# A change to a kernel

A Trainium2 kernel in Tile. Each change is traced through the code before it is run; then its result is given, and at the end why.

## The inputs

From the reference program:

~~~python
kernel_name = 'mk_recurrent_d2_jaxref_r8_5a699d'
~~~

The reference program's inputs, by name, type and shape:

~~~text
L0_attn_x: float32 [1, 1024, 256]
L0_attn_wq: float32 [256, 256]
L0_attn_wk: float32 [256, 64]
L0_attn_wv: float32 [256, 64]
L0_attn_wo: float32 [256, 256]
L0_ffn_gate: float32 [256, 32]
L0_ffn_gate_up_proj: float32 [32, 256, 192]
L0_ffn_down_proj: float32 [32, 96, 256]
L1_attn_W_qkv: float32 [256, 8192]
L1_attn_W_z: float32 [256, 4096]
L1_attn_W_b: float32 [256, 32]
L1_attn_W_a: float32 [256, 32]
L1_attn_conv_w: float32 [8192, 4]
L1_attn_dt_bias: float32 [32]
L1_attn_A_log: float32 [32]
L1_attn_norm_w: float32 [128]
L1_attn_W_out: float32 [4096, 256]
L1_ffn_Wr: float32 [256, 8]
L1_ffn_Wg: float32 [8, 256, 176]
L1_ffn_Wu: float32 [8, 256, 176]
L1_ffn_Wd: float32 [8, 176, 256]
~~~

## The kernel

This version passes the check below. Parts that the changes do not touch are left out, as marked.

~~~python
from contextlib import ExitStack
import concourse.bass as bass
import concourse.tile as tile
from concourse import mybir
from concourse.masks import make_identity
from concourse._compat import with_exitstack
F32 = mybir.dt.float32
FR = mybir.dt.float32r
BF = mybir.dt.bfloat16
AF = mybir.ActivationFunctionType
ALU = mybir.AluOpType
AX = mybir.AxisListType
PSUM = bass.MemoryType.PSUM
# ... lines 14 to 16 left out
T, D = 1024, 256
NT = T // 128
KT = D // 128
# ... lines 20 to 23 left out
def pool_copy(nc, out, in_):
    n = 1
    for s in in_.shape[1:]:
        n *= s
    nc.gpsimd.affine_select(out, in_, [[0, n]], ALU.is_ge, 0.0, base=1, channel_multiplier=0)
def split_weights(nc, pool, tag, shape, loads, bufs=None, raw_bufs=None):
# ... lines 30 to 32 left out
    for sel, src in loads:
# ... lines 34 to 52 left out
def layer_norm(nc, c, pool, x, xn):
    st = pool.tile([128, NT, 6], F32, tag="lnst", name="lnst")
    mv = pool.tile([128, NT, 2], F32, tag="lnmv", name="lnmv")
    rs = pool.tile([128, NT], F32, tag="lnrs", name="lnrs")
# ... lines 57 to 90 left out
class Blocks:
    def __init__(self, nc, dram, name, NE, K, per=1):
        self.nc, self.NE, self.K = nc, NE, K
# ... lines 94 to 100 left out
    def plan(self, keep, pool, p, w):
        nc, NE, K, NB = self.nc, self.NE, self.K, self.n
        I32 = mybir.dt.int32
        def tile(name, shape, dt=F32):
            return pool.tile(shape, dt, tag="pl" + name, name="pl" + name)
        self.wk = keep.tile([128, NT, K], F32, name="wk")
        self.to = keep.tile([128, NT, K], I32, name="to")
        self.of = keep.tile([128, NT, K], I32, name="of")
        self.expert = keep.tile([NB, 1], I32, name="expert")
        before = tile("before", [128, 128], BF)
        nc.gpsimd.memset(before, 1.0)
        nc.gpsimd.affine_select(before, before, [[1, 128]], ALU.is_gt, 0.0, base=0, channel_multiplier=-1)
# ... lines 113 to 138 left out
        slot = tile("slot", [128, NT, NE])
# ... lines 140 to 177 left out
def l0_block(ctx, tc, c, x_d, wq, wk, wv, wo, gate, gup, dproj, x1, dbg=None):
    nc = tc.nc
    NH, NKV, HD = 32, 8, 8
    INTER, NE = 96, 32
    SC = 1.0 / (HD ** 0.5)
    const = ctx.enter_context(tc.tile_pool(name="l0c", bufs=1))
    small = ctx.enter_context(tc.tile_pool(name="l0s", bufs=2))
    qp = const.tile([128, NT, 256], F32, name="qp")
    kp = const.tile([128, NT, 64], F32, name="kp")
# ... lines 187 to 202 left out
    with tc.tile_pool(name="l0a", bufs=1) as pa, tc.tile_pool(name="l0ap", bufs=2, space=PSUM) as pp:
# ... lines 204 to 215 left out
        wh, wl = split_weights(nc, pa, "wqkv", [128, KT, NW], loads)
# ... lines 217 to 236 left out
    pS = loop.enter_context(tc.tile_pool(name="pS", bufs=3, space=PSUM))
# ... lines 238 to 240 left out
    fh = loop.enter_context(tc.tile_pool(name="fh", bufs=2))
    at = loop.enter_context(tc.tile_pool(name="at", bufs=2))
    pl = loop.enter_context(tc.tile_pool(name="pl", bufs=1))
    def experts():
        xb, gw, dw, xT, h, hT = [{} for _ in range(6)]
# ... lines 246 to 256 left out
        def turn_x(b):
# ... lines 258 to 261 left out
            xT[b] = fh.tile([128, 2, KT, 128], F32, tag="xT", name="xT")
# ... lines 263 to 310 left out
    def two_banks(name):
        return pS.tile([128, 2, 512], F32, tag="p", name=name)
    def tr(dst, src, half=None):
# ... lines 314 to 318 left out
    def row_max(g):
# ... lines 320 to 325 left out
        qs = qp[:, :, 32 * g : 32 * g + 32].rearrange("p t (h d) -> p t h d", d=8)
# ... lines 327 to 342 left out
        for half in range(2):
# ... lines 344 to 367 left out
    def attend():
# ... lines 369 to 373 left out
        def turn(g, qb, av):
            asb = at.tile([128, 512], F32, tag="asb", name="asb")
            nc.scalar.copy(asb, av)
            yield
            p = two_banks("py")[:, 0, :].rearrange("p (a b c) -> p a b c", a=4, b=4)
            for j in range(4):
                nc.tensor.transpose(p[:, j, :, :].rearrange("p a b -> p (a b)"), asb[:, 128 * j : 128 * j + 128], c.ident)
            rd = at.tile([128, 4, 4], F32, tag="rd", name="rd")
            nc.vector.reciprocal(rd, p[:, :, :, 8])
            nc.vector.tensor_tensor(ytok[:, 4 * qb : 4 * qb + 4, 32 * g : 32 * g + 32].rearrange("p t (h d) -> p t h d", d=8),
                                    p[:, :, :, 0:8], rd[:, :, :, None].to_broadcast([128, 4, 4, 8]), ALU.mult)
            yield
# ... lines 386 to 395 left out
        for g in range(NKV):
            for qb in range(2):
# ... lines 398 to 400 left out
                for kt in range(nk):
# ... lines 402 to 404 left out
                    for h0 in (0, 2):
                        p = two_banks("p2")
                        diag = kt >= 4 * qb
                        for h in (h0, h0 + 1):
                            nc.tensor.matmul(p[:, h - h0, :n], kz[:, h, 128 * kt : 128 * kt + 128], q2[:, 512 * qb + o : 512 * qb + 512],
# ... lines 410 to 414 left out
                        nc.scalar.activation(e[:, :, :n], p[:, :, :n], AF.Exp, scale=SC)
                        es.append(e)
                        yield
                    finish()
                    late.append(((lambda a=(av, g, nk, kt, o, es): value(*a)), (g, qb, av) if kt == nk - 1 else None))
                    yield
        for _ in range(3):
            finish()
            yield
    ready = {}
    def row_maxima():
        for g in range(NKV):
            yield from row_max(g)
    streams = {"M": row_maxima(), "A": attend(), "F": experts()}
    def run(order):
        for s in order:
            with ExitStack() as st:
                if s in L0PRIO:
                    st.enter_context(tc.high_priority(offset=L0PRIO[s]))
                next(streams[s], None)
    with tc.manual_schedule(engines={mybir.EngineType.PE, mybir.EngineType.SP}):
        run("M" * 13)
# ... lines 437 to 439 left out
        for u in range(steps):
# ... lines 441 to 446 left out
            run("A" + "M" * (m // 2) + "F" * (f // 2) + "A" + "M" * (m - m // 2) + "A" + "F" * (f - f // 2))
        run("MAF" * 60)
    loop.close()
    tail = ctx.enter_context(tc.tile_pool(name="tail", bufs=1))
    pT = ctx.enter_context(tc.tile_pool(name="pT", bufs=2, space=PSUM))
    yh = tail.tile([128, KT, T], FR, name="yh")
    yl = tail.tile([128, KT, T], FR, name="yl")
    transpose_split(nc, c, pT, "pt", ytok, yh, yl)
    for t in range(NT):
        ts = slice(128 * t, 128 * t + 128)
        pf = fo[:, t, :]
        pss = pT.tile([128, D], F32, tag="pss", name="pss")
        for k in range(KT):
            mm3(nc, pss, (yh[:, k, ts], yl[:, k, ts]), (woh[0][:, k, :], woh[1][:, k, :]), k == 0, k == KT - 1)
        th = tail.tile([128, D], F32, tag="gt", name="gt", bufs=2)
        nc.scalar.activation(th, pf, AF.Tanh, scale=0.5)
# ... lines 463 to 467 left out
def setup_consts(nc, pool):
    c = Ctx()
    c.ident = pool.tile([128, 128], F32, name="ident")
    make_identity(nc, c.ident)
    c.identb = pool.tile([128, 128], BF, name="identb")
    nc.vector.tensor_copy(c.identb, c.ident)
    c.upper = pool.tile([128, 128], BF, name="upper")
# ... lines 475 to 496 stand in the diff
    NE, INTER = 8, 176
    NG = NK // 2
    const = ctx.enter_context(tc.tile_pool(name="l1c", bufs=1))
    dram = ctx.enter_context(tc.tile_pool(name="l1d", bufs=1, space=bass.MemoryType.DRAM))
    tiny = ctx.enter_context(tc.tile_pool(name="l1t", bufs=2))
    xnh = const.tile([128, KT, T], FR, name="xnh")
    xnl = const.tile([128, KT, T], FR, name="xnl")
# ... lines 504 to 508 left out
    tri_l = const.tile([128, 128], FR, name="tri_l")
    nc.gpsimd.memset(f32(tri_l), 1.0)
    nc.gpsimd.affine_select(tri_l, f32(tri_l), [[-1, 128]], ALU.is_gt, 0.0, base=0, channel_multiplier=1)
    cw = const.tile([128, 64, 4], F32, name="cw")
# ... lines 513 to 520 stand in the diff
    eR = const.tile([128, NT, NV], F32, name="eR")
    eC = const.tile([128, NT, NV], F32, name="eC")
    wpool = ctx.enter_context(tc.tile_pool(name="w", bufs=2))
    kp = ctx.enter_context(tc.tile_pool(name="k", bufs=1))
    qp = ctx.enter_context(tc.tile_pool(name="q", bufs=1))
    yp = ctx.enter_context(tc.tile_pool(name="y", bufs=1))
    vp = ctx.enter_context(tc.tile_pool(name="v", bufs=NB["v"]))
    pools = {"C": ctx.enter_context(tc.tile_pool(name="pC", bufs=PBUFS["C"], space=PSUM))}
    qss = const.tile([128, NK, NT], F32, name="qss")
    turn = {}
    def ps(name, shape):
        ks = PS[name]
        turn[name] = turn.get(name, -1) + 1
        k = ks[turn[name] % len(ks)]
        return pools[k].tile(shape, F32, tag="p" + k, name=name)
    win = [None, [], []]
    silus = []
    def do_silus():
        while silus:
            d = silus.pop(0)
            table("silu", nc.scalar.activation(d, d, AF.Silu))
    def table(kind, ins):
        if not WINDOWS:
            return
        if kind != win[0]:
            win[0], win[1], win[2] = kind, win[2], []
        for before in win[1]:
            tc.add_manual_dep(ins.ins, before.name, mybir.DependencyInfo(mybir.DependencyClass.NoSync, mybir.DependencyReason.DATA),
                              reason="table sets")
        win[2].append(ins.ins)
    def load_w(src, cols):
        return split_weights(nc, wpool, "w", [128, KT, 256], [(lambda t: t, src[:, cols].rearrange("(k p) n -> p k n", p=128))],
                             bufs=NB["w"], raw_bufs=NB["wr"])
    def project(p, w, j, tsl):
# ... lines 555 to 606 stand in the diff
            b = rc.tile([128, 4, 128], FR, tag="b", name="b", bufs=NB["b"])
            nc.gpsimd.affine_select(b, f32(gs)[:, cc, g, i, :, None].to_broadcast([128, 4, 128]), [[0, 4], [1, 128]], ALU.is_ge, 0.0,
                                    base=0, channel_multiplier=-1)
            nc.tensor.matmul(p, tri_l, b.rearrange("p a b -> p (a b)"), start=(i == 0), stop=(i == 1))
        d = rc.tile([128, 4, 128], F32, tag="d", name="d", bufs=NB["d"])
        table("exp", nc.scalar.activation(d.rearrange("p a b -> p (a b)"), p, AF.Exp))
        return d
    def pre(g, G):
        G.m = [mp.tile([128, 16, 128], F32, tag="m", name="m") for _ in range(2)]
        G.cf = cf = rc.tile([128, NT, 4], F32, tag="cf", name="cf")
        G.kn = kn = rc.tile([128, NT, 2], F32, tag="kn", name="kn")
# ... lines 618 to 623 stand in the diff
            p = ps("pkk", [128, 2, 128])
            for j in range(2):
                k = G.k[j][cc // 4][:, ch]
                nc.tensor.matmul(p[:, j, :], k, k, start=True, stop=True)
            for j in range(2):
                junk = rc.tile([128, 128], BF, tag="junk", name="junk")
                nc.vector.tensor_tensor_reduce(junk, p[:, j, :], c.ident, 1.0, 1e-6, ALU.mult, ALU.add, accum_out=kss[:, cc, j : j + 1])
            nc.vector.reciprocal(rk[:, cc], kss[:, cc])
# ... lines 632 to 649 stand in the diff
        Ad = Adt[:, 0:1024].rearrange("p (a b) -> p a b", b=32)
        Ab = bt.tile([128, 32, 32], F32, tag="b1", name="Ab")
        X = bt.tile([128, 32, 32], F32, tag="b2", name="X")
        tmp = Adt[:, 1024:1296]
        for h in range(2):
            for i in range(4):
                s = slice(32 * i, 32 * i + 32)
                pool_copy(nc, Ad[s, 16 * h : 16 * h + 16], G.m[h][s, :, s])
        nc.vector.transpose(Ab.rearrange("p s t -> p t s"), Ad.rearrange("p u t -> p t u"))
        nc.gpsimd.memset(X, 0.0)
        nc.gpsimd.memset(X.rearrange("p a b -> p (a b)")[:, 0:1024:33], 1.0)
        for j in range(31):
            n, m = 31 - j, j + 1
            t = tmp[:, 0 : n * m].rearrange("p (a b) -> p a b", b=m)
# ... lines 664 to 788 stand in the diff
                nc.vector.tensor_copy(o, pm)
# ... lines 790 to 795 stand in the diff
            n = c1 - c0
            rs = rc.tile([128, 2, 2, n], F32, tag="rs", name="rs")
            qe = rc.tile([128, 2, n], F32, tag="qe", name="qe")
            nc.vector.tensor_scalar(qe, qss[:, 2 * g : 2 * g + 2, c0:c1], 1.28e-4, 1.28e-10, ALU.mult, ALU.add)
            for j in range(2):
                nc.vector.scalar_tensor_tensor(rs[:, j], G.oss[:, j, :, c0:c1], 1.0 / 128, qe[:, j, None, :].to_broadcast([128, 2, n]),
                                               ALU.mult, ALU.add)
            rf = rs.rearrange("p j a b -> p (j a b)")
            rsqrt(nc, tiny, rf, rf, 4 * n)
            for j in range(2):
                h0 = 4 * g + 2 * j
                wzj = load_w(wz, slice(128 * h0, 128 * h0 + 256))
# ... lines 808 to 841 stand in the diff
            p = ps("pout", [128, 512])
            for i in range(2):
                nc.tensor.matmul(p, wol[:, i, dsl], yh[:, i, :], start=(i == 0), stop=False)
                nc.tensor.matmul(p, woh[:, i, dsl], yh[:, i, :], start=False, stop=False)
# ... lines 846 to 856 stand in the diff
            yield from ffn_blocks(b0, b0 + cnt)
            b0 += cnt
    def ffn_blocks(b0, b1):
        HF = INTER // 2
        hold = mp.tile([128, 2, 1024], F32, tag="m", name="fin")
        dws = vp.tile([128, 2, 512], F32, tag="v", name="fdw")
        xb, gw, dw, xT, h, hT = [{} for _ in range(6)]
        def load(b):
            i = b % 2
            xb[b] = hold[:, i, 0:256]
            gw[b] = hold[:, i, 256 : 256 + 4 * INTER].rearrange("p (k g f) -> p k g f", k=KT, g=2)
# ... lines 868 to 870 left out
            for i, w in enumerate((wg, wu)):
                nc.sync.dma_start(gw[b][:, :, i, :], w[bass.ds(e, 1), :, :].rearrange("o (k p) f -> p (o k) f", p=128))
            nc.sync.dma_start(dw[b], wd[bass.ds(e, 1), :, :].rearrange("o (k p) d -> p (o k) d", p=HF))
        def up(b):
            p = ps("pxt", [128, 512])
            for k in range(KT):
                nc.tensor.transpose(p[:, 128 * k : 128 * k + 128], xb[b][:, 128 * k : 128 * k + 128], c.ident)
            gz = yp.tile([128, 512], F32, tag="gz", name="fgz", bufs=NB["gz"])
            xT = gz[:, 0:256].rearrange("p (k t) -> p k t", k=KT)
            h[b] = gz[:, 256 : 256 + INTER]
            nc.scalar.copy(gz[:, 0:256], p[:, 0:256])
            p = ps("pg", [128, 512])
            for k in range(KT):
                nc.tensor.matmul(p[:, 0 : 2 * INTER], xT[:, k, :], gw[b][:, k].rearrange("p g f -> p (g f)"), start=(k == 0), stop=(k == KT - 1))
            g, u = p[:, 0:INTER], p[:, INTER : 2 * INTER]
            nc.scalar.activation(h[b], g, AF.Tanh, scale=0.5)
            nc.vector.scalar_tensor_tensor(h[b], h[b], 1.0, g, ALU.add, ALU.mult)
            nc.vector.tensor_tensor(h[b], h[b], u, ALU.mult)
        def down(b):
            p = ps("pht", [128, 512])
            for k in range(2):
                nc.tensor.transpose(p[0:HF, 128 * k : 128 * k + 128], h[b][:, HF * k : HF * k + HF], c.ident)
            tag = ("yh", "yl")[b % 2]
            hy = yp.tile([128, 512], F32, tag=tag, name="fhy", bufs=NB[tag])
            nc.scalar.copy(hy[0:HF, 0:256], p[0:HF, 0:256])
            p = ps("pd", [128, 512])
            for k in range(2):
                nc.tensor.matmul(p[:, 0:D], hy[0:HF, 128 * k : 128 * k + 128], dw[b][:, k, :], start=(k == 0), stop=(k == 1))
            nc.scalar.copy(hy[:, 256:512], p[:, 0:D])
            nc.sync.dma_start(moe.ys[128 * b : 128 * b + 128, :], hy[:, 256:512])
# ... lines 901 to 906 stand in the diff
            yield
    Gs = [Group() for _ in range(NG)]
    for G in Gs:
        G.d = {}
# ... lines 911 to 935 stand in the diff
        nc.gpsimd.affine_select(tri_u, tri_u, [[1, 128]], ALU.is_ge, 0.0, base=0, channel_multiplier=-1)
        chosen = pa.tile([128, NT, NE], F32, name="chosen")
        ones = pa.tile([128, 128], F32, name="ones")
# ... lines 939 to 950 left out
        nc.sync.dma_start(dt, dtb.rearrange("(o n) -> o n", o=1).to_broadcast([128, NV]))
        nc.sync.dma_start(ea, alog.rearrange("(o n) -> o n", o=1).to_broadcast([128, NV]))
        nc.scalar.activation(ea, ea, AF.Exp)
        loads = []
        for off, (w, n) in zip((0, 32, 64), ((wb, 32), (wa, 32), (wr, 8))):
            loads.append((lambda t, o=off, n=n: t[:, :, o : o + n], w.rearrange("(k p) n -> p k n", p=128)))
        wh, wl = split_weights(nc, pa, "wba", [128, KT, 72], loads)
# ... lines 958 to 964 stand in the diff
                for i in range(4):
                    ts = slice(128 * (4 * h + i), 128 * (4 * h + i) + 128)
                    for k in range(KT):
                        mm3(nc, p[:, i, :], (xnh[:, k, ts], xnl[:, k, ts]), (wh[:, k, :], wl[:, k, :]), k == 0, k == KT - 1)
                nc.scalar.copy(ba[:, 4 * h : 4 * h + 4, :], p)
            nc.vector.tensor_scalar(beta, ba[:, :, 0:32], -87.0, None, ALU.max)
            nc.scalar.activation(beta, beta, AF.Exp, scale=-1.0)
            nc.vector.tensor_scalar(beta, beta, 1.0, None, ALU.add)
            nc.vector.reciprocal(beta, beta)
            nc.vector.tensor_tensor(t0, ba[:, :, 32:64], dt[:, None, :].to_broadcast([128, NT, NV]), ALU.add)
# ... lines 975 to 985 left out
            nc.vector.scalar_tensor_tensor(g, g, -1.0, ea[:, None, :].to_broadcast([128, NT, NV]), ALU.mult, ALU.mult)
# ... lines 987 to 990 left out
            for m, e in ((tri_u, eG), (f32(tri_l), eR), (ones, eC)):
# ... lines 992 to 997 left out
    mp = ctx.enter_context(tc.tile_pool(name="m", bufs=NB["m"]))
    bt = ctx.enter_context(tc.tile_pool(name="bt", bufs=NB["bt"]))
    rc = ctx.enter_context(tc.tile_pool(name="rc", bufs=2))
    for k in "RB":
        pools[k] = ctx.enter_context(tc.tile_pool(name="p" + k, bufs=PBUFS[k], space=PSUM))
    for t in range(NT):
# ... lines 1004 to 1013 stand in the diff
            tag = ("kd", "bv")[k]
            y = rc.tile([128, D], F32, tag=tag, name="yg", bufs=NB[tag])
            moe.gather(t, k, y)
            if k:
                nc.vector.scalar_tensor_tensor(fo[:, t, :], y, moe.wk[:, t, k : k + 1], fo[:, t, :], ALU.mult, ALU.add)
            else:
                nc.scalar.activation(fo[:, t, :], y, AF.Copy, scale=moe.wk[:, t, 0:1])
    sT = mp.tile([128, 2, T], F32, tag="m", name="sT")
    for hf in range(2):
        nc.sync.dma_start(sT[:, :, 512 * hf : 512 * hf + 512], sTd[hf].rearrange("d p t -> p d t"))
    for t in range(NT):
        ts = slice(128 * t, 128 * t + 128)
        xr = rc.tile([128, D], F32, tag="kd", name="xr", bufs=NB["kd"])
        th = rc.tile([128, D], F32, tag="bv", name="th2", bufs=NB["bv"])
        nc.sync.dma_start(xr, x1d[ts, :])
        pf = ps("pfs", [128, D])
        for dd in range(2):
            dsl = slice(128 * dd, 128 * dd + 128)
            nc.tensor.transpose(pf[:, dsl], sT[:, dd, ts], c.ident)
        nc.scalar.activation(th, fo[:, t, :], AF.Silu)
# ... lines 1034 to 1037 left out
def tile_recurrent(
    ctx, tc,
    x, wq, wk, wv, wo, gate, gup, dproj,
    wqkv, wz, wb, wa, convw, dtb, alog, normw, wout, wr, wg, wu, wd,
    out,
):
    nc = tc.nc
    c = setup_consts(nc, ctx.enter_context(tc.tile_pool(name="cst", bufs=1)))
    with ExitStack() as hold:
        xp = hold.enter_context(tc.tile_pool(name="xp", bufs=1, side="right"))
        x1 = xp.tile([128, NT, D], F32, name="x1")
        with ExitStack() as s:
            l0_block(s, tc, c, x[0], wq, wk, wv, wo, gate, gup, dproj, x1)
        with ExitStack() as s:
            l1_block(s, tc, c, x1, wqkv, wz, wb, wa, convw, dtb, alog, normw, wout, wr, wg, wu, wd, out[0], hold.close)
# ... lines 1053 to 1057 left out
def kernel(**inputs):
# ... lines 1059 to 1061 left out
    from concourse import mybir as _mybir
    from concourse.bass_utils import run_bass_kernel_spmd as _run
    nc = _bacc.Bacc("TRN2", target_bir_lowering=False, num_devices=1)
    arrays, args = {}, []
    for name in _INS:
        a = _np.ascontiguousarray(inputs[name])
        arrays[f"in_{name}_dram"] = a
        args.append(nc.dram_tensor(f"in_{name}_dram", a.shape, _mybir.dt.from_np(a.dtype), kind="ExternalInput").ap())
    for i, (shape, dtype) in enumerate(_OUTS):
        dt = _mybir.dt.from_np(_np.dtype(dtype))
        args.append(nc.dram_tensor(f"out_{i}_dram", shape, dt, kind="ExternalOutput").ap())
# ... lines 1073 to 1077 left out
~~~

## The check

Each version is built for the chip and then run in the instruction-level simulator with its race detector on. The run must end, and the outputs must be finite and agree with the reference within bounds. A version can fail by a data race, a semaphore race, a deadlock, NaN or inf, wrong values, a read of memory that it has not written, or a refusal by the build. The simulator fills memory that was never written with NaN and refuses most reads of bytes that still belong to an earlier tile. Tile gives a tile its slot at its first write; tiles of one tag take their slots in the order in which the code first writes them, while other ready work may be reordered; a deadlock over slots is found when the kernel is built.

## Change 1, to the kernel above

~~~diff
--- before.py
+++ after.py
@@ -475,22 +475,17 @@
     nc.gpsimd.memset(c.upper, 0.0)
     nc.gpsimd.affine_select(c.upper, c.upper, [[1, 128]], ALU.is_ge, -1e30, base=0, channel_multiplier=-1)
     return c
-ZT = True
 PBUFS = {'C': 3, 'R': 3, 'B': 2}
 PS = {'pc': 'C', 'pxt': 'C', 'pg': 'C', 'pht': 'C', 'pe': 'B', 'pkk': 'B', 'pm': 'B', 'pm2': 'B', 'pm3': 'B', 'pkq': 'R', 'pt': 'R', 'pk': 'R', 'pw': 'R', 'ps': 'R', 'pmw': 'R', 'pz': 'C', 'pto': 'C', 'pout': 'C', 'pd': 'C', 'pfs': 'R'}
-OLAG = 4
-PRIO = {'P': 3000, 'U': 200, 'K': -1000}
-AB = 'DVE'
-RC = (0, 1000, 1000)
 WINDOWS = True
 FSEG = (12, 11)
-NB = {'k0': 4, 'k1': 4, 'q0': 2, 'q1': 3, 'v': 8, 'm': 4, 'b': 3, 'd': 13, 'yh': 1, 'yl': 1, 'gz': 2, 'w': 3, 'S': 3, 'kd': 4, 'bv': 3, 'W': 1, 'bt': 1, 'tmp': 1, 'wr': 1, 'st': 1, 'ct': 1}
-OR, KD, SP = 'Pool', 'ACT', True
+NB = {'k0': 4, 'k1': 4, 'q0': 2, 'q1': 3, 'v': 8, 'm': 4, 'b': 3, 'd': 13, 'yh': 1, 'yl': 1, 'gz': 2, 'w': 3, 'S': 3, 'kd': 4, 'bv': 4, 'wr': 1, 'st': 1, 'bt': 1}
 GPRIO = 2000
-EARLY = 'KK'
-START = 'UPPPPPPPPPPPPVVVVQQUPPPPKKFFFFFFFFFFFFU'
-STEP = 'OPPPPRPROPOPRPVRVPOURPVRPRPPKKQPPRPQVU'
-LAST = 'RROORRFFROOFFRFFRFFRFFR'
+RPRIO = 200
+START = (("P", 8, 0, 0.3), ("V", 8, 0.02, 0.45), ("Q", 4, 0.2, 0.5), ("U", 1, 0.55, 0.55), ("X", 32, 0.3, 0.6), ("I", 12, 0.65, 1.0), ("F", 24, 0.32, 1.0))
+STEP = (("R", 72, 0, 1), ("K", 5, 0, 0.12), ("U", 1, 0.13, 0.13), ("O", 24, 0, 0.45), ("P", 8, 0.12, 0.45), ("X", 32, 0.45, 0.74), ("V", 8, 0.3, 0.82),
+        ("Q", 3, 0.55, 0.8), ("U", 1, 0.85, 0.85), ("I", 12, 0.75, 1.0))
+LAST = (("R", 72, 0, 1), ("K", 1, 0, 0.1), ("U", 1, 0.12, 0.12), ("O", 24, 0, 0.45), ("O", 12, 0.6, 1.0), ("F", 22, 0.1, 1.0), ("O", 12, 1.0, 1.4))
 def l1_block(ctx, tc, c, x1, wqkv, wz, wb, wa, convw, dtb, alog, normw, wout, wr, wg, wu, wd, out, x1_done=lambda: None):
     nc = tc.nc
     NV, NK = 32, 16
@@ -513,8 +508,7 @@
     nc.sync.dma_start(cw, convw.rearrange("(n p) k -> p n k", p=128))
     nw = const.tile([128, 1], F32, name="nw")
     nc.sync.dma_start(nw, normw.rearrange("(p o) -> p o", o=1))
-    if ZT:
-        nc.vector.tensor_scalar(nw, nw, 0.5, None, ALU.mult)
+    nc.vector.tensor_scalar(nw, nw, 0.5, None, ALU.mult)
     beta = const.tile([128, NT, NV], F32, name="beta")
     gs = const.tile([128, NT, NG, 2, 4], FR, name="gs")
     eG = const.tile([128, NT, NV], F32, name="eG")
@@ -555,52 +549,61 @@
         js = slice(128 * j, 128 * j + 128)
         for k in range(KT):
             mm3(nc, p, (w[0][:, k, js], w[1][:, k, js]), (xnh[:, k, tsl], xnl[:, k, tsl]), k == 0, k == KT - 1)
-    def conv_tile(w, j, n, dst):
-        for h, d in enumerate(dst):
-            p = ps("pc", [128, 512])
-            project(p, w, j, slice(512 * h, 512 * h + 512))
-            if h:
-                nc.scalar.activation(d[:, 3:512], p[:, 3:512], AF.Copy, scale=cw[:, n, 3:4])
-                nc.vector.scalar_tensor_tensor(d[:, 0:3], p[:, 0:3], cw[:, n, 3:4], last, ALU.mult, ALU.add)
-            else:
-                nc.scalar.activation(d, p, AF.Copy, scale=cw[:, n, 3:4])
-            for i in (2, 1, 0):
-                o = 3 - i
-                nc.vector.scalar_tensor_tensor(d[:, o:512], p[:, 0 : 512 - o], cw[:, n, i : i + 1], d[:, o:512], ALU.mult, ALU.add)
-            if not h:
-                last = tiny.tile([128, 3], F32, tag="last", name="last")
-                nc.vector.tensor_scalar(last, p[:, 509:512], cw[:, n, 0:1], None, ALU.mult)
-                for i in (1, 2):
-                    nc.vector.scalar_tensor_tensor(last[:, 0 : 3 - i], p[:, 509 + i : 512], cw[:, n, i : i + 1], last[:, 0 : 3 - i], ALU.mult, ALU.add)
-        silus.extend(dst)
-        if not WINDOWS:
-            do_silus()
+    lasts = {}
+    def conv_half(w, j, n, h, d):
+        p = ps("pc", [128, 512])
+        project(p, w, j, slice(512 * h, 512 * h + 512))
+        if h:
+            nc.scalar.activation(d[:, 3:512], p[:, 3:512], AF.Copy, scale=cw[:, n, 3:4])
+            nc.vector.scalar_tensor_tensor(d[:, 0:3], p[:, 0:3], cw[:, n, 3:4], lasts.pop(n), ALU.mult, ALU.add)
+        else:
+            nc.scalar.activation(d, p, AF.Copy, scale=cw[:, n, 3:4])
+        for i in (2, 1, 0):
+            o = 3 - i
+            nc.vector.scalar_tensor_tensor(d[:, o:512], p[:, 0 : 512 - o], cw[:, n, i : i + 1], d[:, o:512], ALU.mult, ALU.add)
+        if not h:
+            last = lasts[n] = tiny.tile([128, 3], F32, tag="last", name="last", bufs=6)
+            nc.vector.tensor_scalar(last, p[:, 509:512], cw[:, n, 0:1], None, ALU.mult)
+            for i in (1, 2):
+                nc.vector.scalar_tensor_tensor(last[:, 0 : 3 - i], p[:, 509 + i : 512], cw[:, n, i : i + 1], last[:, 0 : 3 - i], ALU.mult, ALU.add)
+        silus.append(d)
     class Group:
         pass
-    def halves(pool, tag, b0, b1):
-        return [pool.tile([128, 512], F32, tag=tag + str(h), name=tag, bufs=b) for h, b in enumerate((b0, b1))]
+    def half(pool, tag, h):
+        return pool.tile([128, 512], F32, tag=tag + str(h), name=tag, bufs=NB[tag + str(h)])
+    def late_q(g, G):
+        if G.q[1][1] is None:
+            w = load_w(wqkv, slice(256 * g, 256 * g + 256))
+            G.q[1][1] = half(qp, "q", 1)
+            conv_half(w, 1, 2 * g + 1, 1, G.q[1][1])
     def proj_k(g, G):
-        G.k = []
+        G.k = [[None, None], [None, None]]
         w = load_w(wqkv, slice(2048 + 256 * g, 2048 + 256 * g + 256))
-        for j in range(2):
-            G.k.append(halves(kp, "k", NB["k0"], NB["k1"]))
-            conv_tile(w, j, 16 + 2 * g + j, G.k[j])
-            yield
+        for h in range(2):
+            for j in range(2):
+                G.k[j][h] = half(kp, "k", h)
+                conv_half(w, j, 16 + 2 * g + j, h, G.k[j][h])
+                yield
+        if g:
+            late_q(g - 1, Gs[g - 1])
+        yield
     def proj_q(g, G):
-        G.q = []
+        G.q = [[None, None], [None, None]]
         w = load_w(wqkv, slice(256 * g, 256 * g + 256))
         for j in range(2):
-            G.q.append(halves(qp, "q", NB["q0"], NB["q1"]))
-            conv_tile(w, j, 2 * g + j, G.q[j])
-            yield
+            for h in range(2 - (g > 0 and j)):
+                G.q[j][h] = half(qp, "q", h)
+                conv_half(w, j, 2 * g + j, h, G.q[j][h])
+                yield
     def proj_v(g, G):
         G.v = []
         for j in range(2):
             w = load_w(wqkv, slice(4096 + 512 * g + 256 * j, 4096 + 512 * g + 256 * j + 256))
             G.v.append([vp.tile([128, 2, 512], F32, tag="v", name="v") for _ in range(2)])
             for i in range(2):
-                conv_tile(w, i, 32 + 4 * g + 2 * j + i, [v[:, i, :] for v in G.v[j]])
-                yield
+                for h in range(2):
+                    conv_half(w, i, 32 + 4 * g + 2 * j + i, h, G.v[j][h][:, i, :])
+                    yield
     def decay(g, cc):
         p = ps("pe", [128, 512])
         for i in range(2):
@@ -618,6 +621,7 @@
         hs = slice(4 * g, 4 * g + 4)
         kss = rc.tile([128, NT, 2], F32, tag="kss", name="kss")
         rk = rc.tile([128, NT, 2], F32, tag="rk", name="rk")
+        G.kss, G.rk = kss, rk
         for cc in range(NT):
             ch = slice(128 * (cc % 4), 128 * (cc % 4) + 128)
             G.d[cc] = d = decay(g, cc)
@@ -632,18 +636,12 @@
             nc.vector.scalar_tensor_tensor(cf[:, cc].rearrange("p (a b) -> p a b", b=2), beta[:, cc, hs].rearrange("p (a b) -> p a b", b=2),
                                            -1.0, rk[:, cc, :, None].to_broadcast([128, 2, 2]), ALU.mult, ALU.mult)
             m4 = G.m[cc // 4][:, 4 * (cc % 4) : 4 * (cc % 4) + 4, :]
-            if AB == "DVE":
-                for u in range(4):
-                    nc.vector.scalar_tensor_tensor(m4[:, u], p[:, u // 2, :], cf[:, cc, u : u + 1], d[:, u, :], ALU.mult, ALU.mult)
-            elif AB == "Pool":
-                for u in range(4):
-                    nc.scalar.activation(m4[:, u], p[:, u // 2, :], AF.Copy, scale=cf[:, cc, u : u + 1])
-                nc.gpsimd.tensor_tensor(m4, m4, d, ALU.mult)
-            else:
-                nc.vector.tensor_tensor(m4.rearrange("p (a b) t -> p a b t", b=2), p[:, :, None, :].to_broadcast([128, 2, 2, 128]), d.rearrange("p (a b) t -> p a b t", b=2), ALU.mult)
-                nc.gpsimd.tensor_tensor(m4, m4, cf[:, cc, :, None].to_broadcast([128, 4, 128]), ALU.mult)
+            for u in range(4):
+                nc.vector.scalar_tensor_tensor(m4[:, u], p[:, u // 2, :], cf[:, cc, u : u + 1], d[:, u, :], ALU.mult, ALU.mult)
             nc.gpsimd.affine_select(d, d, [[0, 4], [1, 128]], ALU.is_ge, 0.0, base=0, channel_multiplier=-1)
             yield
+    def solve(g, G):
+        kss, rk, kn = G.kss, G.rk, G.kn
         rsqrt(nc, tiny, rk.rearrange("p a b -> p (a b)"), kss.rearrange("p a b -> p (a b)"), 2 * NT)
         nc.vector.scalar_tensor_tensor(kn, kss, -1.0, rk, ALU.mult, ALU.mult)
         Adt = bt.tile([128, 2048], F32, tag="b0", name="Ad")
@@ -664,125 +662,138 @@
             nc.vector.tensor_tensor(t, Ab[:, j, j + 1 : 32, None].to_broadcast([128, n, m]),
                                     X[:, j, None, 0:m].to_broadcast([128, n, m]), ALU.mult)
             nc.vector.tensor_tensor(X[:, j + 1 : 32, 0:m], X[:, j + 1 : 32, 0:m], t, ALU.add)
-            if j % 8 == 7:
-                yield
+            yield
         Un = bt.tile([128, 32, 64], F32, tag="b0", name="Un")
         Ut = bt.tile([128, 32, 32], F32, tag="b1", name="Ut")
         nc.vector.transpose(Un[:, :, 0:32].rearrange("p u j -> p j u"), X.rearrange("p i j -> p j i"))
         nc.vector.transpose(Ut.rearrange("p u i -> p i u"), X)
         nc.gpsimd.memset(Un[0:32, :, 32:64], 0.0)
         pool_copy(nc, Un[32:64, :, 32:64], Un[32:64, :, 0:32])
+        G.Un, G.Ut = Un, Ut
         yield
+    def inverse(g, G):
         P = bt.tile([128, 32, 32], F32, tag="b2", name="P")
-        for h in range(2):
-            us = slice(16 * h, 16 * h + 16)
-            M = G.m[h]
-            for i in range(4):
-                s = slice(32 * i, 32 * i + 32)
-                pool_copy(nc, M[s, :, s], Ut[s, us])
-            nc.gpsimd.memset(M[32:64, :, 0:32], 0.0)
-            nc.gpsimd.memset(M[96:128, :, 64:96], 0.0)
-            nc.gpsimd.memset(M[64:128, :, 0:64], 0.0)
-            p = ps("pm", [128, 16, 32])
-            for u in range(16):
-                uu = 16 * h + u
-                nc.tensor.matmul(p[32:64, u, :], M[0:32, u, 32:64], Un[0:32, uu, 0:32], start=True, stop=True, tile_position=(0, 32))
-                nc.tensor.matmul(p[96:128, u, :], M[64:96, u, 96:128], Un[64:96, uu, 0:32], start=True, stop=True, tile_position=(64, 96))
-            nc.scalar.copy(P[32:64, us, :], p[32:64])
-            nc.scalar.copy(P[96:128, us, :], p[96:128])
-            p = ps("pm", [128, 16, 32])
-            for u in range(16):
-                uu = 16 * h + u
-                nc.tensor.matmul(p[0:32, u, :], P[32:64, uu, :], Ut[32:64, uu, :], start=True, stop=True, tile_position=(32, 0))
-                nc.tensor.matmul(p[32:64, u, :], Ut[32:64, uu, :], P[32:64, uu, :], start=True, stop=True, tile_position=(32, 32))
-                nc.tensor.matmul(p[64:96, u, :], P[96:128, uu, :], Ut[96:128, uu, :], start=True, stop=True, tile_position=(96, 64))
-            nc.scalar.copy(M[0:32, :, 32:64], p[0:32])
-            nc.scalar.copy(Un[32:64, us, 0:32], p[32:64])
-            nc.scalar.copy(M[64:96, :, 96:128], p[64:96])
-            yield
-            for q in range(2):
-                qs = slice(8 * q, 8 * q + 8)
-                p = ps("pm2", [128, 8, 64])
-                P2 = P[64:128, us].rearrange("p (a b) c -> p a (b c)", b=2)
-                for u in range(8):
-                    uu = 8 * q + u
-                    nc.tensor.matmul(p[64:128, u, :], M[0:64, uu, 64:128], Un[0:64, 16 * h + uu, :], start=True, stop=True, tile_position=(0, 64))
-                nc.scalar.copy(P2, p[64:128])
-                p = ps("pm3", [64, 8, 64])
-                for u in range(8):
-                    uu = 8 * q + u
-                    nc.tensor.matmul(p[:, u, :], P2[:, u, :], M[64:128, uu, 64:128], start=True, stop=True, tile_position=(64, 0))
-                nc.scalar.copy(M[0:64, qs, 64:128], p)
-            yield
-    def rec(g, G, cc):
+        turns = [inverse_half(G, h, P) for h in range(2)]
+        for _ in range(6):
+            for t in turns:
+                next(t)
+                yield
+    def inverse_half(G, h, P):
+        Un, Ut = G.Un, G.Ut
+        us = slice(16 * h, 16 * h + 16)
+        M = G.m[h]
+        for i in range(4):
+            s = slice(32 * i, 32 * i + 32)
+            pool_copy(nc, M[s, :, s], Ut[s, us])
+        nc.gpsimd.memset(M[32:64, :, 0:32], 0.0)
+        nc.gpsimd.memset(M[96:128, :, 64:96], 0.0)
+        nc.gpsimd.memset(M[64:128, :, 0:64], 0.0)
+        p = ps("pm", [128, 16, 32])
+        for u in range(16):
+            uu = 16 * h + u
+            nc.tensor.matmul(p[32:64, u, :], M[0:32, u, 32:64], Un[0:32, uu, 0:32], start=True, stop=True, tile_position=(0, 32))
+            nc.tensor.matmul(p[96:128, u, :], M[64:96, u, 96:128], Un[64:96, uu, 0:32], start=True, stop=True, tile_position=(64, 96))
+        nc.scalar.copy(P[32:64, us, :], p[32:64])
+        nc.scalar.copy(P[96:128, us, :], p[96:128])
+        yield
+        p = ps("pm", [128, 16, 32])
+        for u in range(16):
+            uu = 16 * h + u
+            nc.tensor.matmul(p[0:32, u, :], P[32:64, uu, :], Ut[32:64, uu, :], start=True, stop=True, tile_position=(32, 0))
+            nc.tensor.matmul(p[32:64, u, :], Ut[32:64, uu, :], P[32:64, uu, :], start=True, stop=True, tile_position=(32, 32))
+            nc.tensor.matmul(p[64:96, u, :], P[96:128, uu, :], Ut[96:128, uu, :], start=True, stop=True, tile_position=(96, 64))
+        nc.scalar.copy(M[0:32, :, 32:64], p[0:32])
+        nc.scalar.copy(Un[32:64, us, 0:32], p[32:64])
+        nc.scalar.copy(M[64:96, :, 96:128], p[64:96])
+        yield
+        for q in range(2):
+            qs = slice(8 * q, 8 * q + 8)
+            p = ps("pm2", [128, 8, 64])
+            P2 = P[64:128, us].rearrange("p (a b) c -> p a (b c)", b=2)
+            for u in range(8):
+                uu = 8 * q + u
+                nc.tensor.matmul(p[64:128, u, :], M[0:64, uu, 64:128], Un[0:64, 16 * h + uu, :], start=True, stop=True, tile_position=(0, 64))
+            nc.scalar.copy(P2, p[64:128])
+            yield
+            p = ps("pm3", [64, 8, 64])
+            for u in range(8):
+                uu = 8 * q + u
+                nc.tensor.matmul(p[:, u, :], P2[:, u, :], M[64:128, uu, 64:128], start=True, stop=True, tile_position=(64, 0))
+            nc.scalar.copy(M[0:64, qs, 64:128], p)
+            yield
+    def recs(g, G):
+        G.S = [None, None]
+        G.oss = rc.tile([128, 2, 2, NT], F32, tag="oss", name="oss")
         hs = slice(4 * g, 4 * g + 4)
-        ch = slice(128 * (cc % 4), 128 * (cc % 4) + 128)
-        M, cf = G.m[cc // 4], G.cf
-        mt = G.d[cc]
-        p = ps("pkq", [128, 2, 128])
-        for j in range(2):
-            nc.tensor.matmul(p[:, j, :], G.k[j][cc // 4][:, ch], G.q[j][cc // 4][:, ch], start=True, stop=True)
-        m4 = mt.rearrange("p (a b) t -> p a b t", b=2)
-        nc.vector.tensor_tensor(m4, p[:, :, None, :].to_broadcast([128, 2, 2, 128]), m4, ALU.mult)
-        for j in range(2):
-            kh = 2 * g + j
-            kc, qc = G.k[j][cc // 4][:, ch], G.q[j][cc // 4][:, ch]
-            vc = G.v[j][cc // 4][:, :, ch]
+        st = {}
+        def chan(cc):
+            return cc // 4, slice(128 * (cc % 4), 128 * (cc % 4) + 128)
+        def scores(cc):
+            hf, ch = chan(cc)
+            p = ps("pkq", [128, 2, 128])
+            for j in range(2):
+                nc.tensor.matmul(p[:, j, :], G.k[j][hf][:, ch], G.q[j][hf][:, ch], start=True, stop=True)
+            m4 = G.d[cc].rearrange("p (a b) t -> p a b t", b=2)
+            nc.vector.tensor_tensor(m4, p[:, :, None, :].to_broadcast([128, 2, 2, 128]), m4, ALU.mult)
+        def turn(cc, j):
+            hf, ch = chan(cc)
             h0 = 4 * g + 2 * j
+            v, q = G.v[j][hf][:, :, ch], G.q[j][hf][:, ch]
             pt = ps("pt", [128, 4, 128])
-            for i, src in enumerate((kc, vc[:, 0, :], vc[:, 1, :], qc)):
+            for i, src in enumerate((G.k[j][hf][:, ch], v[:, 0, :], v[:, 1, :], q)):
                 nc.tensor.transpose(pt[:, i, :], src, c.ident)
             kd = rc.tile([128, 2, 128], F32, tag="kd", name="kd", bufs=NB["kd"])
             bv = rc.tile([128, 2, 128], F32, tag="bv", name="bv", bufs=NB["bv"])
-            W = rc.tile([128, 2, 128], F32, tag="W", name="W", bufs=NB["W"])
-            if KD == "DVE":
-                nc.vector.tensor_tensor(kd, pt[:, 0:1, :].to_broadcast([128, 2, 128]),
-                                        eR[:, cc, h0 : h0 + 2, None].to_broadcast([128, 2, 128]), ALU.mult)
-            for i in range(2):
-                if KD == "ACT":
-                    nc.scalar.activation(kd[:, i, :], pt[:, 0, :], AF.Copy, scale=eR[:, cc, h0 + i : h0 + i + 1])
             nc.scalar.activation(bv, pt[:, 1:3, :], AF.Copy, scale=G.kn[:, cc, j : j + 1])
+            for i in range(2):
+                nc.scalar.activation(kd[:, i, :], pt[:, 0, :], AF.Copy, scale=eR[:, cc, h0 + i : h0 + i + 1])
             sq = rc.tile([128, 128], BF, tag="sq", name="sq")
-            nc.scalar.activation(sq, pt[:, 3, :], AF.Square, accum_out=qss[:, kh, cc : cc + 1])
-            S = G.S[j] if cc else None
-            if cc:
-                pk = ps("pk", [128, 2, 2, 128])
-                Sf = S.rearrange("p a b -> p (a b)")
-                with tc.high_priority(offset=RC[0]):
-                    nc.tensor.matmul(pk[:, 0], kc, Sf, start=True, stop=True)
-                    for i in range(2):
-                        nc.vector.scalar_tensor_tensor(bv[:, i, :], pk[:, 0, i, :], eG[:, cc, h0 + i : h0 + i + 1], bv[:, i, :],
-                                                       ALU.mult, ALU.add)
-                nc.tensor.matmul(pk[:, 1], qc, Sf, start=True, stop=True)
+            nc.scalar.activation(sq, pt[:, 3, :], AF.Square, accum_out=qss[:, 2 * g + j, cc : cc + 1])
+            st[cc, j] = kd, bv
+        def state(cc, j):
+            hf, ch = chan(cc)
+            h0 = 4 * g + 2 * j
+            v = G.v[j][hf][:, :, ch]
+            kd, bv = st[cc, j]
+            if not cc:
+                return
+            pk = ps("pk", [128, 2, 2, 128])
+            Sf = G.S[j].rearrange("p a b -> p (a b)")
+            nc.tensor.matmul(pk[:, 0], G.k[j][hf][:, ch], Sf, start=True, stop=True)
+            with tc.high_priority(offset=RPRIO):
                 for i in range(2):
-                    nc.scalar.activation(vc[:, i, :], pk[:, 1, i, :], AF.Copy, scale=eG[:, cc, h0 + i : h0 + i + 1])
-            with tc.high_priority(offset=RC[1]):
-                pw = ps("pw", [128, 2, 2, 128])
+                    nc.vector.scalar_tensor_tensor(bv[:, i, :], pk[:, 0, i, :], eG[:, cc, h0 + i : h0 + i + 1], bv[:, i, :], ALU.mult, ALU.add)
+            nc.tensor.matmul(pk[:, 1], G.q[j][hf][:, ch], Sf, start=True, stop=True)
+            for i in range(2):
+                nc.scalar.activation(v[:, i, :], pk[:, 1, i, :], AF.Copy, scale=eG[:, cc, h0 + i : h0 + i + 1])
+        def delta(cc, j):
+            kd, bv = st[cc, j]
+            pw = st[cc, j, 0] = ps("pw", [128, 2, 2, 128])
+            for i in range(2):
+                nc.tensor.matmul(pw[:, 0, i, :], G.m[cc // 4][:, 4 * (cc % 4) + 2 * j + i, :], bv[:, i, :], start=True, stop=True)
+            with tc.high_priority(offset=RPRIO):
                 for i in range(2):
-                    nc.tensor.matmul(pw[:, 0, i, :], M[:, 4 * (cc % 4) + 2 * j + i, :], bv[:, i, :], start=True, stop=True)
+                    nc.scalar.activation(bv[:, i, :], pw[:, 0, i, :], AF.Copy, scale=G.cf[:, cc, 2 * j + i : 2 * j + i + 1])
+        def update(cc, j):
+            hf, ch = chan(cc)
+            h0 = 4 * g + 2 * j
+            kd, W = st.pop((cc, j))
+            pS = st.pop((cc, j, 0))[:, 1]
+            if cc + 1 < NT:
                 for i in range(2):
-                    nc.scalar.activation(W[:, i, :], pw[:, 0, i, :], AF.Copy, scale=cf[:, cc, 2 * j + i : 2 * j + i + 1])
-            if cc + 1 < NT:
-                with tc.high_priority(offset=RC[2]):
-                    pS = ps("ps", [128, 2, 128])
-                    for i in range(2):
-                        nc.tensor.matmul(pS[:, i, :], kd[:, i, :], W[:, i, :], start=True, stop=True)
+                    nc.tensor.matmul(pS[:, i, :], kd[:, i, :], W[:, i, :], start=True, stop=True)
                 S2 = rc.tile([128, 2, 128], F32, tag="S", name="S", bufs=NB["S"])
-                if cc and not SP:
-                    for i in range(2):
-                        nc.vector.scalar_tensor_tensor(S2[:, i, :], S[:, i, :], eC[:, cc, h0 + i : h0 + i + 1], pS[:, i, :],
-                                                       ALU.mult, ALU.add)
-                elif cc:
-                    nc.gpsimd.tensor_tensor(S2, S, eC[:, cc, h0 : h0 + 2, None].to_broadcast([128, 2, 128]), ALU.mult)
-                    with tc.high_priority(offset=RC[2]):
+                with tc.high_priority(offset=RPRIO):
+                    if cc:
+                        nc.gpsimd.tensor_tensor(S2, G.S[j], eC[:, cc, h0 : h0 + 2, None].to_broadcast([128, 2, 128]), ALU.mult)
                         nc.vector.tensor_tensor(S2, S2, pS, ALU.add)
-                else:
-                    nc.vector.tensor_copy(S2, pS)
+                    else:
+                        nc.vector.tensor_copy(S2, pS)
                 G.S[j] = S2
             pm = ps("pmw", [128, 2, 128])
             for i in range(2):
-                nc.tensor.matmul(pm[:, i, :], mt[:, 2 * j + i, :], W[:, i, :], start=True, stop=True)
-            o = vc
+                nc.tensor.matmul(pm[:, i, :], G.d[cc][:, 2 * j + i, :], W[:, i, :], start=True, stop=True)
+            o = G.v[j][hf][:, :, ch]
             if cc:
                 nc.vector.tensor_tensor(o, o, pm, ALU.add)
             else:
@@ -790,6 +801,32 @@
             for i in range(2):
                 sq = rc.tile([128, 128], BF, tag="sq", name="sq")
                 nc.scalar.activation(sq, o[:, i, :], AF.Square, accum_out=G.oss[:, j, i, cc : cc + 1])
+        scores(0)
+        yield
+        turn(0, 0)
+        yield
+        turn(0, 1)
+        yield
+        for cc in range(NT):
+            more = cc + 1 < NT
+            for j in range(2):
+                state(cc, j)
+                yield
+            if more:
+                scores(cc + 1)
+                yield
+            for j in range(2):
+                delta(cc, j)
+                yield
+            if more:
+                turn(cc + 1, 0)
+                yield
+            for j in range(2):
+                update(cc, j)
+                yield
+            if more:
+                turn(cc + 1, 1)
+                yield
     def outp(g, G):
         parts = [(0, 4), (4, 8)] if g == NG - 1 else [(0, 8)]
         for c0, c1 in parts:
@@ -808,34 +845,31 @@
                 woj = split_weights(nc, wpool, "w", [128, 2, D], [
                     (lambda t: t, wout[128 * h0 : 128 * h0 + 256, :].rearrange("(i p) d -> p i d", p=128))], bufs=NB["w"], raw_bufs=NB["wr"])
                 for hf in range(c0 // 4, c1 // 4):
-                    out_half(g, G, j, hf, rs[:, j, :, 4 * hf - c0 : 4 * hf - c0 + 4], wzj, woj)
-                    yield
+                    yield from out_half(g, G, j, hf, rs[:, j, :, 4 * hf - c0 : 4 * hf - c0 + 4], wzj, woj)
     def out_half(g, G, j, hf, rs, wzj, woj):
         woh, wol = woj
         tsl = slice(512 * hf, 512 * hf + 512)
         yh = yp.tile([128, 2, 512], FR, tag="yh", name="yh", bufs=NB["yh"])
         yl = yp.tile([128, 2, 512], FR, tag="yl", name="yl", bufs=NB["yl"])
+        gzs = []
         for i in range(2):
             o = G.v[j][hf][:, i, :].rearrange("p (c d) -> p c d", d=128)
-            if OR == "Pool":
-                nc.gpsimd.tensor_tensor(o, o, rs[:, i, :, None].to_broadcast([128, 4, 128]), ALU.mult)
-            else:
-                for q in range(4):
-                    nc.scalar.activation(o[:, q, :], o[:, q, :], AF.Copy, scale=rs[:, i, q : q + 1])
+            nc.gpsimd.tensor_tensor(o, o, rs[:, i, :, None].to_broadcast([128, 4, 128]), ALU.mult)
             p = ps("pz", [128, 512])
             project(p, wzj, i, tsl)
             gz = yp.tile([128, 512], F32, tag="gz", name="gz", bufs=NB["gz"])
-            if ZT:
-                nc.scalar.activation(gz, p, AF.Tanh, scale=0.5)
-                nc.vector.scalar_tensor_tensor(gz, gz, 1.0, p, ALU.add, ALU.mult)
-            else:
-                table("silu", nc.scalar.activation(gz, p, AF.Silu))
+            nc.scalar.activation(gz, p, AF.Tanh, scale=0.5)
+            nc.vector.scalar_tensor_tensor(gz, gz, 1.0, p, ALU.add, ALU.mult)
+            gzs.append((o, gz))
+            yield
+        for i, (o, gz) in enumerate(gzs):
             pt = ps("pto", [128, 4, 128])
             for q in range(4):
                 nc.tensor.transpose(pt[:, q, :], o[:, q, :], c.ident)
             nc.vector.scalar_tensor_tensor(gz, gz, nw, pt.rearrange("p a b -> p (a b)"), ALU.mult, ALU.mult)
             nc.scalar.copy(yh[:, i, :], gz)
             nc.gpsimd.tensor_tensor(yl[:, i, :], gz, f32(yh[:, i, :]), ALU.subtract)
+            yield
         st = yp.tile([128, 2, 512], F32, tag="st", name="st", bufs=NB["st"])
         for dd in range(2):
             dsl = slice(128 * dd, 128 * dd + 128)
@@ -846,11 +880,14 @@
             for i in range(2):
                 nc.tensor.matmul(p, woh[:, i, dsl], yl[:, i, :], start=False, stop=(i == 1))
             nc.scalar.copy(st[:, dd, :], p)
+            if not dd:
+                yield
         dst = sTd[hf].rearrange("d p t -> p d t")
         if 2 * g + j == 0:
             nc.gpsimd.dma_start(dst, st)
         else:
             nc.gpsimd.dma_start(dst, st, accum_op=ALU.add)
+        yield
     def ffn():
         b0 = 0
         for cnt in FSEG:
@@ -901,6 +938,7 @@
         load(b0)
         for b in range(b0, b1):
             up(b)
+            yield
             if b + 1 < b1:
                 load(b + 1)
             down(b)
@@ -911,25 +949,22 @@
     def all_groups(unit, *lists):
         for g in range(NG):
             yield from unit(g, Gs[g])
-    def recs(g, G):
-        G.S = [None, None]
-        G.oss = rc.tile([128, 2, 2, NT], F32, tag="oss", name="oss")
-        for cc in range(NT):
-            rec(g, G, cc)
-            yield
     def flush():
         while True:
             do_silus()
             yield
-    streams = {"K": all_groups(proj_k), "P": all_groups(pre), "V": all_groups(proj_v), "Q": all_groups(proj_q),
-               "R": all_groups(recs), "O": all_groups(outp), "F": ffn(), "U": flush()}
-    def run(order):
-        for s in order:
-            if s in PRIO:
-                with tc.high_priority(offset=PRIO[s]):
-                    next(streams[s], None)
-            else:
-                next(streams[s], None)
+    def keys():
+        yield from all_groups(proj_k)
+        late_q(NG - 1, Gs[NG - 1])
+        yield
+    streams = {"K": keys(), "P": all_groups(pre), "X": all_groups(solve), "I": all_groups(inverse), "V": all_groups(proj_v),
+               "Q": all_groups(proj_q), "R": all_groups(recs), "O": all_groups(outp), "F": ffn(), "U": flush()}
+    def weave(*lists):
+        items = []
+        for s, n, a, b in lists:
+            items += [(a + (b - a) * (i + 0.5) / n, s) for i in range(n)]
+        for _, s in sorted(items, key=lambda x: x[0]):
+            next(streams[s], None)
     with tc.tile_pool(name="l1a", bufs=1) as pa, tc.tile_pool(name="l1ap", bufs=2, space=PSUM) as pp:
         tri_u = pa.tile([128, 128], F32, name="tri_u")
         nc.gpsimd.memset(tri_u, 1.0)
@@ -958,7 +993,9 @@
         layer_norm(nc, c, tiny, x1, xn)
         nc.sync.dma_start(xnd.rearrange("(t p) d -> p t d", p=128), xn)
         transpose_split(nc, c, pp, "ptr", xn, xnh, xnl)
-        run(EARLY)
+        for _ in range(5):
+            next(streams["K"])
+        next(streams["U"])
         with tc.high_priority(offset=GPRIO):
             for h in range(2):
                 p = pp.tile([128, 4, 72], F32, tag="pq", name="pq")
@@ -1004,10 +1041,10 @@
         xt = rc.tile([128, D], F32, tag="kd", name="xt", bufs=NB["kd"])
         nc.sync.dma_start(xt, xnd[128 * t : 128 * t + 128, :])
         moe.scatter(tc, t, xt)
-    run(START)
-    for g in range(NG):
-        run(LAST if g == NG - 1 else STEP if g else STEP.replace("O", "", OLAG))
-    run("FFFF" + "".join(s * 16 for s in "PROF"))
+    with tc.manual_schedule(engines={mybir.EngineType.PE}):
+        weave(*START)
+        for g in range(NG):
+            weave(*(LAST if g == NG - 1 else [x for x in STEP if g or x[0] != "O"]))
     fo = mp.tile([128, NT, D], F32, tag="m", name="fo")
     for t in range(NT):
         for k in range(2):
~~~

### Trace

1. Hunks in order.
   - Constants: `OLAG`, `PRIO`, `OR`, `KD`, `SP`, `ZT` go. `NB` has `bv` 4 and no `W`, and keeps `yh` 1, `yl` 1, `gz` 2. `START`, `STEP` and `LAST` become lists of (stream, count, start, end).
   - `nw`: the halving is unconditional.
   - Convolution: `conv_tile` becomes `conv_half`; the carry sits in `lasts` with 6 buffers. `late_q` delays one q tile.
   - `pre`/`solve`/`inverse`: one stream is split into P, X and I, handing over `G.kss`, `G.rk`, `G.Un`, `G.Ut`.
   - `rec` becomes `recs` with finer yields. `W` now lives in `bv`, and `ps` lives in `pw[:, 1]`.
   - `out_half` becomes a generator with yields while `gz`, `yh`, `yl` and `st` are live.
   - `ffn_blocks`: a yield between `up` and `down`.
   - Streams: `weave` orders them by position, under `tc.manual_schedule(engines={mybir.EngineType.PE})`.

2. Yield counts against the lists.
   - `recs`: 3, then 9 for each of seven cc, then 6, which is 72; R is 72.
   - `solve`: 31 + 1 = 32. `inverse`: 6 × 2 = 12, and `inverse_half` has 1 + 1 + 2 × 2 = 6 yields.
   - `proj_k`: 4 + 1 = 5. `proj_q`: 4 for g = 0, since `2 - (g > 0 and j)` gives 2, and 3 afterwards. `proj_v`: 8.
   - `out_half`: 2 + 2 + 1 + 1 = 6, four per group, so `outp` is 24.
   - F: 2 per block, so 24 for 12 blocks and 22 for 11.
   All counts agree, so each stream sits at a group border when a step starts.

3. Are values ready when read? In a step K ends at 0.108, U runs at 0.13, and P starts at 0.12 + 0.33·0.5/8 = 0.141, so k has had its Silu. `late_q(g)` runs in K's fifth item. `G.q[1][1]` is first needed by `scores(4)`, R item 32, at 0.451. V and Q end before U at 0.85. P ends at 0.429 and X begins after 0.45. In `LAST`, K at 0.05 runs `late_q(7)` and U follows at 0.12. This closes.

4. New reuse in `recs`. `delta` reads `bv` by matmul into `pw[:, 0]`, then ACT overwrites `bv`, a dependence Tile sees. `kd, W = st.pop((cc, j))` gets that `bv`. `pw` is 512 fp32, one bank, and every matmul into it is a complete group with `start=True, stop=True`. The Trainium skill's PSUM page says `first_mm` clears bits and not data, so `pw[:, 0]` survives the later write of `pw[:, 1]`. Pool R holds at most two `pw` plus one `pt` or `pmw`, which is 3. `kd` and `bv` have three live of 4. This closes.

5. With PE held to code order, a first write whose tile PE work needs must not wait for a slot that only PE work behind it in the code frees; a slot freed by earlier code is enough. Tag `d`, 13 slots: P item 6 at 0.388 needs its seventh new tile. `update(cc, 1)` is R item 10 + 9cc for cc up to 6, so cc 0 and 1 are done (0.146, 0.271) and cc 2 is not (0.396): 6 + 7 = 13. Item 7 at 0.429 gives 5 + 8 = 13. It fits.
   Tag `q0`: cc 3's reads end at item 31, 0.44, and Q starts at 0.59. Tag `v`: `outp` leaves its four tiles at 0.066, 0.178, 0.29 and 0.403, against V's new tiles at 0.333, 0.398, 0.593 and 0.658. Tag `w`: O holds two and K or V one, which is 3. All fit.

6. `bt` has 1 slot per tag. `Un` takes `b0` after `Ad`, `Ut` takes `b1` after `Ab`, `P` takes `b2` after `X`. `inverse` ends before the next `solve`. The two halves use separate `us` columns of `P` and separate `G.m` tiles. Closed.

7. `yh` and `yl` have 1 slot each and two users: `out_half`, and `down(b)` with `tag = ("yh", "yl")[b % 2]`. Can `down` fall between `out_half`'s first write of `yh` and its last read? `out_half` items: 0 and 1 do `pz`; 2 does `pto` and `nc.scalar.copy(yh[:, i, :], gz)` for i = 0; 3 for i = 1; 4 and 5 do the `pout` matmuls that read `yh`. So the tile is live from item 2 to item 5.
   Only `LAST` mixes O with F. O is ("O", 24, 0, 0.45): item i at 0.45(i + 0.5)/24. F is ("F", 22, 0.1, 1.0): item k at 0.1 + 0.9(k + 0.5)/22.
   F item 0 is `load(12)` and `up(12)`, at 0.1205. F item 1 is `down(12)`, at 0.1614; 12 % 2 = 0, tag `yh`.
   O item 8 is at 0.1594 and O item 9 at 0.1781. Item 8 is local item 2 of the second `out_half` of `outp(6)`, which has just written `yh[:, 0, :]`.
   So `down(12)` is traced inside the live range.

8. What follows there. `hy`'s first write, `nc.scalar.copy(hy[0:HF, 0:256], p[0:HF, 0:256])`, needs the only `yh` slot. That slot is freed after the `pout` matmuls of O items 10 and 11. `down(12)` then issues `nc.tensor.matmul(p[:, 0:D], hy[0:HF, ...` on PE, ahead of items 9 to 11 in code order. PE waits for `hy`, `hy` waits for the slot, the slot waits for `pout`, and `pout` stands behind `pd` on PE. Tag order gives `yh` to `out_half` first, so no other allocation breaks the cycle.

9. Could PE run `pout` earlier? `with tc.manual_schedule(engines={mybir.EngineType.PE})` encloses the whole `weave`, and its name and argument say that PE follows the written order. The earlier kernel had neither: `out_half` ran without a yield, so the two uses of `yh` did not nest.

10. Tag `gz`, 2 slots: `fgz` from `up(12)` is live to `down(12)`, while O items 6 and 7 want two more. The second waits on item 8's last use of the first or on `down(12)`'s transposes, whichever frees a slot first, and neither needs it: pool C holds `pz`, `pto` and `pht` in 3 slots. That wait alone can end; the `yh` cycle cannot.

11. Weighing. Counts, value order and the PSUM sharing close. The `yh` cycle in `LAST` is fixed by the positions and the single slot, whatever the timing of other engines. The forecast is a deadlock over slots, found at build; the remaining doubt is how strictly `manual_schedule` pins PE order.

Verdict before the run: it deadlocks (chance of passing: 6 in 100).

### Result

The version deadlocked.

~~~text
DeadlockException: Deadlock detected!
Tile S_19350 (needed by I-19351, InstTensorTensor from kernel.py::788) is waiting for a slot of tag 'S' (without tag= or offset=, a tile's tag is its name) of pool 'rc' (bufs=3); all of that tag's slots are held by S_19123, S_19146, S_19337.
Tile wh_19815 (needed by I-19818, InstDMACopy from kernel.py::35) is waiting for a slot of tag 'wh' (without tag= or offset=, a tile's tag is its name) of pool 'w' (bufs=3); all of that tag's slots are held by wh_18949, wh_19265, wh_19271.
Tile fhy_19192 (needed by I-19193, InstTensorCopy from kernel.py::932) is waiting for a slot of tag 'yh' of pool 'y' (bufs=1); all of that tag's slots are held by yh_19108.
Tile wr_19820 (needed by I-19823, InstDMACopy from kernel.py::34) is waiting for a slot of tag 'wr' (without tag= or offset=, a tile's tag is its name) of pool 'w' (bufs=1); all of that tag's slots are held by wr_19814.
If the tiles on a line above must be live at the same time, raise bufs= for their tag or give some of them another tag.
  line 1110, in kernel: with _tile.TileContext(nc, schedule_with_timeline_sim=True) as tc:
~~~

## Trying a fix

Steps 7 and 8 found this fault: `fhy_19192` waits for tag `yh`, `bufs=1`, held by `yh_19108`. The `S`, `wh` and `wr` lines are likely work stopped behind PE. A repair in `LAST` can place every up/down pair between whole six-item `out_half` runs, which covers `gz` and `yl` too.

~~~diff
--- before.py
+++ after.py
@@ -486,5 +486,7 @@
 STEP = (("R", 72, 0, 1), ("K", 5, 0, 0.12), ("U", 1, 0.13, 0.13), ("O", 24, 0, 0.45), ("P", 8, 0.12, 0.45), ("X", 32, 0.45, 0.74), ("V", 8, 0.3, 0.82),
         ("Q", 3, 0.55, 0.8), ("U", 1, 0.85, 0.85), ("I", 12, 0.75, 1.0))
-LAST = (("R", 72, 0, 1), ("K", 1, 0, 0.1), ("U", 1, 0.12, 0.12), ("O", 24, 0, 0.45), ("O", 12, 0.6, 1.0), ("F", 22, 0.1, 1.0), ("O", 12, 1.0, 1.4))
+LAST = (("R", 72, 0, 1), ("K", 1, 0, 0.1), ("U", 1, 0.12, 0.12), ("O", 6, 0, 0.08), ("F", 4, 0.08, 0.14), ("O", 6, 0.14, 0.22), ("F", 4, 0.22, 0.28),
+        ("O", 6, 0.28, 0.36), ("F", 4, 0.36, 0.42), ("O", 6, 0.42, 0.5), ("F", 4, 0.5, 0.6), ("O", 6, 0.6, 0.75), ("F", 4, 0.75, 0.85),
+        ("O", 6, 0.85, 1.0), ("F", 2, 1.0, 1.0), ("O", 12, 1.0, 1.4))
 def l1_block(ctx, tc, c, x1, wqkv, wz, wb, wa, convw, dtb, alog, normw, wout, wr, wg, wu, wd, out, x1_done=lambda: None):
     nc = tc.nc
~~~

The windows are disjoint, so no `down` or `up` lies inside an `out_half`; O still totals 48 and F 22. The first F item, at 0.0875, follows the release of one `v` tile. `outp(7)` starts at 0.6125, after `update(3, 1)` at about 0.52. No buffer is added, so space is unchanged. The remaining risk is a slot cycle or a wrong value elsewhere that the build had not reached. Chance of passing: 82 in 100.

The patched version passed the check.

The run confirms that the slot cycle is gone and the outputs agree; it does not test each window alone, and the patched version was not run on a chip. The patch cures the fault: the new positions in `LAST` keep `up` and `down` outside every `out_half`. It gives up weaving F between the O items of one `out_half`, while R still interleaves with both. `LAST` is the only list that weaves F with O.

## Why change 1 failed

A wait for a slot can end only if the work that frees it does not stand, on an engine pinned to code order, behind work that needs the waiting tile. The build's slot rule and `tc.manual_schedule(engines={mybir.EngineType.PE})` give this. In the earlier passing kernel `out_half` had no inner yield and l1 had no PE manual order, so the two uses did not nest.

On a chip. The build stops while the instructions are being ordered, so no program exists and nothing reaches a chip.

The trace in hindsight. The forecast was right. Steps 7 and 8 decided it, and their positions hold when recounted. Step 9 inferred from the name that `manual_schedule` pins PE to written order; the deadlock bears that out. Its sentence "The earlier kernel had neither" holds for `l1_block` only: `l0_block` already ran its streams under `tc.manual_schedule`.

Step 10 weighed `gz` for `up(12)` alone. By the same arithmetic `up(15)`, F item 6, stands at 0.3659, just after O item 19 at 0.3656, when items 18 and 19 have taken both `gz` slots. Its `pg` matmul waits for `fgz`, and the first slot is freed only after the `pto` transposes of O item 20 at 0.3844, which stand behind `pg` on PE. That is a second cycle, recounted from the code and not printed by the message; the patched version closes it with the same windows.

Step 5 did not cover tag `S`, which the message lists, likely as a consequence.

To carry over. When a generator gains yields while it holds tiles of a tag with few slots and one engine is pinned to code order, place every other user of those tags on the woven timeline. Check each of them, not the first alone: when all slots of the tag are taken, none whose work on the pinned engine needs a slot may stand ahead of all the pinned work that would free one.
